# A change to a kernel

A Trainium2 kernel in raw Bass. Each change is traced through the code before it is run; then its result is given, and at the end why.

## The inputs

The reference program's inputs, by name, type and shape:

~~~text
x: float32 [64, 64, 1024]
itok_B_4_50: int32 [64]
itok_B_0_15: int32 [64]
L0_cond_A: float32 [64, 1024, 16]
L0_cond_B: float32 [64, 16, 1024]
L0_cond2_weights: float32 [16, 64, 64]
L0_ffn_W_base: float32 [1024, 1024]
L0_ffn_b_base: float32 [1024]
L0_ffn_W_router: float32 [8, 1024]
L0_ffn_A_stack: float32 [8, 16, 1024]
L0_ffn_B_stack: float32 [8, 1024, 16]
~~~

## The kernel

This version passes the check below. Parts that the changes do not touch are left out, as marked.

~~~python
from contextlib import ExitStack
import concourse.bass as bass
import numpy as np
from concourse import mybir
F32 = mybir.dt.float32
F32R = mybir.dt.float32r
I32 = mybir.dt.int32
U32 = mybir.dt.uint32
ALU = mybir.AluOpType
ACT = mybir.ActivationFunctionType
P = 128
NS, C, L = 64, 64, 1024
R = 16
E = 8
NT = NS * C // P
SPT = P // C
GS = P // R
NG = NS // GS
TPG = NT // NG
KC = L // P
Q = L // 4
H = L // 2
TR = SPT * R
STK = 3 * TR
BG = P // TR
HW = E * R + E
NCE = Q + 2
LAG = 3
U = 4
NROW = 5
NMIX = 3
RB = 3
NSEL = 5
LORA_SCALE = 2.0
TALL = P + 1 + E
SMALL = TALL + P + STK
DCOLS = 2 * NCE + 6 * Q + NCE
KCOLS = 5 * Q
def constants():
    def cos(n):
        return np.cos(2 * np.pi * (n % L) / L)
    def sin(n):
        s = np.sin(2 * np.pi * (n % L) / L)
        return np.where(n % H == 0, 0.0, s)
    i = np.arange(P)
    even = np.concatenate([2 * i, H - 2 * i])
# ... lines 47 to 60 left out
    def chunks(m):
        return [m[:P], m[P:]]
    dft = np.concatenate([*chunks(ce), *chunks(se), *chunks(co), *chunks(so), mid], axis=1)
    c = np.arange(Q)
# ... lines 65 to 78 left out
    small[:, TALL + P:] = np.tile(np.eye(TR), (BG, 3))
    return {"dft": dft.astype(np.float32), "back": back.astype(np.float32),
            "small": small.astype(np.float32)}
def build(nc, x, attn_ids, mix_ids, ad_a, ad_b, mix_w, w_base, b_base, w_router, a_stack, b_stack,
          dft, back, small, out):
    with ExitStack() as ctx:
        def sb(name, shape, dt=F32):
            return ctx.enter_context(nc.sbuf_tensor(name, shape, dt))
        y2_d = [nc.dram_tensor(f"y2_d{u}", (P * 2 * L, 1), F32, kind="Internal").ap() for u in range(U)]
# ... lines 88 to 104 left out
def tiles(nc, v):
# ... lines 106 to 110 left out
    with ExitStack() as ctx:
        def sb(name, shape, dt=F32):
            return ctx.enter_context(nc.sbuf_tensor(name, shape, dt))
        def ps(name, cols):
            return ctx.enter_context(nc.psum_tensor(name, [P, cols], F32))
        def sem(name):
            return ctx.enter_context(nc.semaphore(name))
        row = [sb(f"row{n}", [P, L]) for n in range(NROW)]
        adapter = [sb(f"adapter{k}", [STK, 2 * L], F32R) for k in range(2)]
        mix = [sb(f"mix{n}", [P, P]) for n in range(NMIX)]
        hc = sb("hc", [P, P])[:, :]
        turn = sb("turn", [P, L])
        xt = turn[:, :].rearrange("p (k c) -> p k c", k=KC)
        x2 = turn[:, :].rearrange("p (k r) -> p k r", k=KC)
        sq = turn[:, :].rearrange("p (a b h r) -> p a b h r", a=2, b=2, h=2)
        pw = [turn[:, a * 2 * 2 * P:a * 2 * 2 * P + 2 * P] for a in range(2)]
# ... lines 127 to 159 left out
        ht_lo = sb("ht_lo", [P, P], F32R)
        x2_hi = sb("x2_hi", [P, KC, P], F32R)
        x2_lo = sb("x2_lo", [P, KC, P], F32R)
        r1 = sb("r1", [P, L])
        a_raw = r1[:, :].rearrange("p (s j r) -> p s j r", s=GS, j=KC)
        at = r1
        r2 = sb("r2", [P, 2 * (H + 1)])
        a_perm = r2[:, 0:L].rearrange("p (j c) -> p j c", j=KC)
# ... lines 168 to 174 left out
        g_lo = sb("g_lo", [P, 2, L], F32R)
        t_ps, x_ps, o_ps = ps("t_ps", L), ps("x_ps", L), ps("o_ps", L)
        h_ps, c_ps = ps("h_ps", 512), ps("c_ps", 512)
        ht_ps = h_ps[:, 256:256 + P]
# ... lines 179 to 189 left out
        b_in = sem("b_in")
        row_in = [sem(f"row_in{n}") for n in range(NROW)]
        mix_in = [sem(f"mix_in{n}") for n in range(NMIX)]
        adapter_in = [sem(f"adapter_in{k}") for k in range(2)]
        y_saved = sem("y_saved")
        rolled_in = [sem(f"rolled_in{n}") for n in range(RB)]
        out_saved = [sem(f"out_saved{n}") for n in range(NROW)]
        bst_side = sem("bst_side")
        st_ps = sem("st_ps")
# ... lines 199 to 224 left out
        corr_mm = sem("corr_mm")
        x2_mm = sem("x2_mm")
        h_mm = sem("h_mm")
        ht_mm = sem("ht_mm")
# ... lines 229 to 237 left out
        ht_h = sem("ht_h")
        x2_f = sem("x2_f")
        x2_h = sem("x2_h")
        bx_out = sem("bx_out")
        s_lo = sem("s_lo")
# ... lines 243 to 248 left out
        ht_l = sem("ht_l")
        x2_l = sem("x2_l")
        out_add = sem("out_add")
        cleared = sem("cleared")
# ... lines 253 to 255 left out
        TOPS, RS, FS = 15, 9, 6
        SUMS = NSEL + 1
        a_st, r_st = row[3], row[1]
        b_st = row[2][:, :].rearrange("p (e j r) -> p e j r", e=E, j=KC)
        b_side = bias[:, :].rearrange("p (j c) -> p j c", j=KC)
        back_st, mid_st = y, eo[:, 1:3, :].rearrange("p a c -> p (a c)")
        s_low0 = ht_lo[0:TR, :]
        w_buf = [rolled[0], rolled[1], rolled[2], row[4], row[3], row[4], row[3], bias]
        FILL = 3
        def slots(slot, first):
            for s in range(first, NT + LAG):
                slot(s, s % U, s // U)
        def folds_1(eng, g):
            eng.wait_ge(at_out, 2 * g + 2)
            fwd, rev = at[:, 1:H], at[:, L - 1:H:-1]
            eng.tensor_tensor(fold1[:, 0, 1:H], fwd, rev, ALU.add).then_inc(f1, 1)
            eng.tensor_tensor(fold1[:, 1, 1:H], fwd, rev, ALU.subtract).then_inc(f1, 1)
            eng.tensor_copy(fold1[:, 0, 0:H + 1:H], at[:, 0:H + 1:H]).then_inc(f1, 1)
        def folds_2(eng, g):
            eng.wait_ge(f1, 3 * g + 3)
            if g > 0:
                eng.wait_ge(bt_ps, g)
            s, d = fold1[:, 0, :], fold1[:, 1, :]
            eng.tensor_tensor(fold2[:, 0, :], s[:, 0:Q], s[:, H:Q:-1], ALU.add).then_inc(f2, 1)
            eng.tensor_tensor(fold2[:, 1, :], s[:, 0:Q], s[:, H:Q:-1], ALU.subtract).then_inc(f2, 1)
            eng.tensor_tensor(fold2[:, 2, 1:Q], d[:, 1:Q], d[:, H - 1:Q:-1], ALU.subtract).then_inc(f2, 1)
            eng.tensor_tensor(fold2[:, 3, 1:Q], d[:, 1:Q], d[:, H - 1:Q:-1], ALU.add).then_inc(f2, 1)
            eng.tensor_copy(fold2[:, 2:4, 0:1], fold1[:, :, Q:Q + 1]).then_inc(f2, 1)
        def has_attn(s):
            return s < NT
        def has(t):
            return 0 <= t < NT
        def has_group(g):
            return g < NG
        def adapter_loads(u, i):
            return (i * (U // 2) + u // 2 + u % 2) * 48
        def load_w(eng, m):
            eng.dma_start(w_buf[m][:, :], v["w_base"].rearrange("(m p) i -> m p i", p=P)[m]).then_inc(w_in[m], 16)
        @blk.sync
        def _(sp):
            x_t = x.rearrange("(t b) c l -> t (b c) l", b=SPT)
            out_t = out.rearrange("(t b) c l -> t (b c) l", b=SPT)
            a_src = v["ad_a"].rearrange("n (p j) r -> n p (j r)", p=P)
            a_dst = r1[:, :].rearrange("p (s f) -> p s f", s=GS)
            def sample_id(n, most):
                return sp.value_load(ids[0:1, bass.ds(n, 1)], min_val=0, max_val=most)
            def sample_a(s, n):
                sp.dma_start(a_dst[:, s, :], a_src[bass.ds(n, 1)].rearrange("o p f -> (o p) f")).then_inc(a_in, 16)
            def sample_b(s, n, dst=b_raw):
                sp.dma_start(dst[s * R:(s + 1) * R, :],
                             v["ad_b"][bass.ds(n, 1)].rearrange("o r l -> (o r) l")).then_inc(b_in, 16)
            def load_a(g):
                for s in range(GS):
                    n = sample_id(g * GS + s, NS - 1)
                    if s == 0:
                        sp.wait_ge(g_h, 2 * g)
                        sp.wait_ge(g_lo_at, g)
                        sp.wait_ge(f1, 3 * g)
                    sample_a(s, n)
            def load_b(g):
                for s in range(GS):
                    n = sample_id(g * GS + s, NS - 1)
                    if s == 0:
                        sp.wait_ge(ft_ps, g + 1)
                    sample_b(s, n)
            def load_row(t):
                n = t % NROW
                if t >= NROW:
                    sp.wait_ge(out_saved[n], t // NROW * 16)
                elif t == 1:
                    sp.wait_ge(st_ps, 1)
# ... lines 327 to 330 left out
                elif t == 4:
                    sp.wait_ge(w_ps, 12)
                sp.dma_start(row[n][:, :], x_t[t]).then_inc(row_in[n], 16)
            def load_adapter(t, u, i):
                if u == (1 if i == 0 else 0):
                    sp.wait_ge(g_h, 2 * i + 2)
                    sp.wait_ge(g_lo_at, i + 1)
                    sp.wait_ge(g_lo_sp, i + 1)
                if t >= 3:
                    sp.wait_ge(y_mm, t - 1)
                k = u % 2
                for n, src in enumerate((g_hi, g_lo, g_hi)):
                    sp.dma_start(adapter[k][n * TR:(n + 1) * TR, :].bitcast(F32),
                                 src[u * TR:(u + 1) * TR, :, :].bitcast(F32).rearrange("p a l -> p (a l)")
                                 ).then_inc(adapter_in[k], 16)
            def load_mix(t):
                if t >= NMIX:
                    sp.wait_ge(x2_mm, 2 * (t - NMIX) + 2)
                to = mix[t % NMIX]
                for b in range(SPT):
                    n = sample_id(t * SPT + b + NS, v["mix_w"].shape[0] - 1)
                    sp.dma_start(to[b * C:(b + 1) * C, b * C:(b + 1) * C],
                                 v["mix_w"][bass.ds(n, 1)].rearrange("o c d -> (o c) d")
                                 ).then_inc(mix_in[t % NMIX], 16)
            def slot(s, u, i):
                un, in_ = (u + 1) % U, i + (u + 1) // U
                if has_attn(s + 1):
                    load_adapter(s + 1, un, in_)
                    load_row(s + 1)
                if u == 3 and has_group(i + 2):
                    load_a(i + 2)
                if u == 2 and has_group(i + 1):
                    load_b(i + 1)
                t = s - LAG
                if has(t):
                    sp.wait_ge(out_add, t + 1)
                    sp.dma_start(out_t[t], row[t % NROW][:, :]).then_inc(out_saved[t % NROW], 16)
                if has_attn(s + 1):
                    load_mix(s + 1)
# ... lines 370 to 378 left out
            for s in range(GS):
                sample_b(s, first[s] if s < half else sample_id(s, NS - 1), row[4])
            load_w(sp, 0)
            sp.dma_start(row[2][:, :].rearrange("p (e f) -> p e f", e=E),
                         v["b_stack"].rearrange("e (p j) r -> p e (j r)", p=P)).then_inc(st_in, 16)
            sp.dma_start(a_st[:, :], v["a_stack"].rearrange("e r d -> (e r) d")).then_inc(st_in, 16)
# ... lines 385 to 417 left out
            slots(slot, FILL)
            for n in range(NROW):
                sp.wait_ge(out_saved[n], 16 * len(range(n, NT, NROW)))
        @blk.tensor
        def _(pe):
            def three(dst, pairs, start, stop):
                n, last = 0, None
                todo = [(a, b) for (ah, al), (bh, bl) in pairs for a, b in ((ah, bh), (ah, bl), (al, bh))]
                for a, b in todo:
                    last = pe.matmul(dst, a, b, start=start and n == 0, stop=stop and n == len(todo) - 1)
                    n += 1
                return last
            def transposed(dst, chunks):
                for n, src in enumerate(chunks):
                    last = pe.transpose(dst[:, n * P:(n + 1) * P], src, ident)
                return last
            def a_transposed(g):
                pe.wait_ge(a_side, g + 1)
                transposed(x_ps, [a_perm[:, j, :] for j in range(KC)]).then_inc(at_ps, 1)
            def fold_transposed(g):
                pe.wait_ge(f2, 5 * g + 5)
                transposed(x_ps, [fold2[:, j // 2, (j % 2) * P:(j % 2 + 1) * P] for j in range(KC)]
                           ).then_inc(ft_ps, 1)
            def a_spectrum(g, odd):
                if not odd:
                    pe.wait_ge(ft_out, g + 1)
                def mm(dst, c, at0, width, start=False, stop=False, rows=P):
                    return pe.matmul(dst, ft[0:rows, c, :], dft_m[0:rows, at0:at0 + width], start=start, stop=stop,
                                     skip_group_check=True)
                ev, od = x_ps[:, 0:512], x_ps[:, 512:1024]
                sines = 2 * NCE
                if not odd:
                    mm(ev[:, 0:NCE], 0, 0, NCE, start=True)
                    mm(ev[:, 0:NCE], 1, NCE, NCE)
                    mm(ev[:, 0:NCE], 4, DCOLS - NCE, NCE, rows=TR)
                    mm(ev[:, Q:2 * Q], 4, sines, Q)
                    mm(ev[:, Q:2 * Q], 5, sines + Q, Q, stop=True)
                    return
                mm(od[:, 0:Q], 2, sines + 2 * Q, Q, start=True)
                mm(od[:, 0:Q], 3, sines + 3 * Q, Q)
                mm(od[:, Q:2 * Q], 6, sines + 4 * Q, Q)
                mm(od[:, Q:2 * Q], 7, sines + 5 * Q, Q, stop=True).then_inc(sp_ps, 1)
            def spectrum0():
                pe.wait_ge(g_h, 2)
                pe.wait_ge(g_lo_at, 1)
                pe.wait_ge(g_lo_sp, 1)
                pe.wait_ge(s_lo, 1)
                for c in range(KC):
                    cols = slice(c * P, (c + 1) * P)
                    last = three(t_ps[:, cols], [((g_hi[0:TR, 1, cols], g_lo[0:TR, 1, cols]),
                                                  (s_t[0:TR, :], s_low0))], True, True)
                last.then_inc(spec_mm, 1)
            def adapter_out0():
                pe.wait_ge(sq_out, 1)
                for h in range(2):
                    cols = slice(h * 512, (h + 1) * 512)
                    last = three(t_ps[:, cols], [((s_t[0:TR, :], s_low0),
                                                  (g_hi[0:TR, 0, cols], g_lo[0:TR, 0, cols]))], True, True)
                last.then_inc(y_mm, 1)
            def b_transposed(g, src=b_raw, dst=x_ps):
                pe.wait_ge(b_in, (g + 1) * 16 * GS)
                transposed(dst, [src[:, j * P:(j + 1) * P] for j in range(KC)]).then_inc(bt_ps, 1)
            def x_transposed(s, half):
                rows = row[s % NROW]
                if half == 0:
                    pe.wait_ge(row_in[s % NROW], (s // NROW + 1) * 16)
                    if s > 0:
                        pe.wait_ge(y_free, s)
                for c in range(4 * half, 4 * half + 4):
                    last = pe.transpose(t_ps[:, c * P:(c + 1) * P], rows[:, c * P:(c + 1) * P], ident)
                last.then_inc(xt_ps, 1)
            def b_times_x(s, u, i):
                if u == 0:
                    pe.wait_ge(bt_out, i + 1)
                for c in range(KC):
                    if c % 4 == 0:
                        pe.wait_ge(xt_out, 2 * s + 1 + c // 4)
                    q = c % BG
                    last = pe.matmul(bx_ps[q * TR:(q + 1) * TR, :], bt[:, c, u * TR:(u + 1) * TR], xt[:, c, :],
                                     start=c < BG, stop=c >= KC - BG)
                last.then_inc(bx_mm, 1)
            def bx_repeated(s):
                pe.wait_ge(bx_out, s + 1)
                pe.matmul(s_ps, repeat, bx, start=True, stop=True).then_inc(s_mm, 1)
            def spectrum(s, u, i):
                pe.wait_ge(adapter_in[u % 2], adapter_loads(u, i))
                pe.wait_ge(s_lo, s + 1)
                pe.wait_ge(xt_out, 2 * s + 2)
                for c in range(KC):
                    last = pe.matmul(t_ps[:, c * P:(c + 1) * P], adapter[u % 2][:, L + c * P:L + (c + 1) * P],
                                     s_t[:, :], start=True, stop=True)
                last.then_inc(spec_mm, 1)
            def adapter_out(s, u):
                pe.wait_ge(sq_out, s + 1)
                for h in range(2):
                    last = pe.matmul(t_ps[:, h * 512:(h + 1) * 512], s_t[:, :],
                                     adapter[u % 2][:, h * 512:(h + 1) * 512], start=True, stop=True)
                last.then_inc(y_mm, 1)
            def correlation(s):
                if s > 0:
                    pe.wait_ge(top_step, TOPS * (s - 1) + 2)
                pe.wait_ge(eo_h, s + 1)
                pe.wait_ge(eo_l, s + 1)
                def pair(n):
                    return (eo_hi[:, n, :], eo_lo[:, n, :]), (back_hi[:, n, :], back_lo[:, n, :])
                three(c_ps[:, 0:Q], [pair(2), pair(3)], True, True)
                three(c_ps[:, Q:2 * Q], [pair(0), pair(1)], True, False)
                pe.matmul(c_ps[:, Q:2 * Q], eo_hi[:, 4, :], back_hi[:, 4, :], start=False, stop=False)
                pe.matmul(c_ps[:, Q:2 * Q], eo_lo[:, 4, :], back_hi[:, 4, :], start=False, stop=True
                          ).then_inc(corr_mm, 1)
            def mixed(t):
                pe.wait_ge(mix_in[t % NMIX], (t // NMIX + 1) * 32)
                pe.wait_ge(sum_step, SUMS * t + SUMS)
                for c in range(KC):
                    last = pe.matmul(x_ps[:, c * P:(c + 1) * P], row[t % NROW][:, c * P:(c + 1) * P], mix[t % NMIX][:, :],
                                     start=True, stop=True)
                    if c % 4 == 3:
                        last.then_inc(x2_mm, 1)
            def project(t):
                if t > 0:
                    pe.wait_ge(ht_l, t)
                for c in range(KC):
                    if c % 4 == 0:
                        pe.wait_ge(x2_f, 2 * t + 1 + c // 4)
                    last = pe.matmul(h_ps[:, 0:HW], x2[:, c, :], aw[:, c, :], start=c == 0, stop=c == KC - 1)
                last.then_inc(h_mm, 1)
            def h_transposed(t):
                pe.wait_ge(hc_out, t + 1)
                pe.transpose(ht_ps, hc, ident).then_inc(ht_mm, 1)
            def base(t, c):
                if c % 4 == 0:
                    pe.wait_ge(x2_l, 2 * t + 1 + c // 4)
                if c == 0 and t > 0:
                    pe.wait_ge(out_add, t)
                for h in range(2):
                    cols = slice(h * 512, (h + 1) * 512)
                    three(o_ps[:, cols], [((x2_hi[:, c, :], x2_lo[:, c, :]),
                                           (wt_hi[:, c, cols], wt_lo[:, c, cols]))], c == 0, False)
            def experts(t):
                pe.wait_ge(ht_l, t + 1)
                for h in range(2):
                    cols = slice(h * 512, (h + 1) * 512)
                    last = three(o_ps[:, cols], [((ht_hi[:, :], ht_lo[:, :]), (bs_hi[:, cols], bs_lo[:, cols]))],
                                 False, True)
                last.then_inc(out_mm, 1)
            def w_transposed(m):
                pe.wait_ge(w_in[m], 16)
                for h in range(2):
                    if m > 0:
                        pe.wait_ge(w_l, 2 * m - 1 + h)
                    for k in range(4 * h, 4 * h + 4):
                        last = pe.transpose(o_ps[:, k * P:(k + 1) * P], w_buf[m][:, k * P:(k + 1) * P], ident)
                    last.then_inc(w_ps, 1)
            def aw_transposed():
                pe.wait_ge(st_in, 48)
                for k in range(KC):
                    dst = (h_ps, c_ps, o_ps)[k // 3][:, (512 if k >= 6 else 0) + k % 3 * HW:]
                    pe.transpose(dst[:, 0:P], a_st[:, k * P:(k + 1) * P], ident)
                    last = pe.transpose(dst[:, P:HW], r_st[0:E, k * P:(k + 1) * P], ident[0:E, 0:E])
                last.then_inc(st_ps, 1)
            def bs_transposed():
                pe.wait_ge(bst_side, 1)
                transposed(x_ps, [b_side[:, j, :] for j in range(KC)]).then_inc(st_ps, 1)
            def slot(s, u, i):
                t, m, g = s - LAG, s - LAG + 1, i + 1
                attn, ffn, prep = has_attn(s), has(t), has_group(g)
                if ffn:
                    project(t)
                for c in range(KC):
                    if ffn:
                        base(t, c)
                    if c == 0 and u == 2 and prep:
                        if ffn:
                            pe.wait_ge(x2_l, 2 * t + 2)
                        fold_transposed(g)
                    if c == 0 and attn:
                        x_transposed(s, 0)
                        x_transposed(s, 1)
                    if c == 2 and attn:
                        b_times_x(s, u, i)
                    if c == 2 and u == 0 and prep and ffn:
                        pe.wait_ge(x2_l, 2 * t + 2)
                    if c == 2 and u == 0 and prep:
                        a_transposed(g)
                    if c == 3 and attn:
                        bx_repeated(s)
                    if c == 3 and u == 2 and prep:
                        a_spectrum(g, False)
                    if c == 4 and attn:
                        spectrum(s, u, i)
                    if c == 4 and u == 2 and prep:
                        a_spectrum(g, True)
                    if c == 4 and u == 3 and prep:
                        b_transposed(g)
                    if c == 5 and attn:
                        adapter_out(s, u)
                    if c == 5 and ffn:
                        h_transposed(t)
                if ffn:
                    experts(t)
                if has(m):
                    if prep and u == 0:
                        pe.wait_ge(at_out, 2 * g + 2)
                    if prep and u == 2:
                        pe.wait_ge(g_h, 2 * g + 2)
                        pe.wait_ge(g_lo_sp, g + 1)
                    if prep and u == 3:
                        pe.wait_ge(bt_out, g + 1)
                    mixed(m)
                if attn:
                    correlation(s)
# ... lines 629 to 631 left out
            x_transposed(0, 1)
            b_transposed(0, row[4], o_ps)
            fold_transposed(0)
            b_times_x(0, 0, 0)
# ... lines 636 to 639 left out
            bx_repeated(0)
            a_spectrum(0, True)
            pe.wait_ge(w_l, 2)
            aw_transposed()
# ... lines 644 to 672 left out
            adapter_out(2, 2)
            a_spectrum(1, True)
            w_transposed(6)
            w_transposed(7)
# ... lines 677 to 683 left out
        def _(act):
            def copy(dst, src):
                return act.activation(dst, src, ACT.Copy)
            def flat(ap, rule):
                return ap.rearrange(rule)
            def side_by_side(dst, src):
                return copy(dst.rearrange("p j (s r) -> p j s r", s=GS), src.rearrange("p s j r -> p j s r"))
            def a_beside(g):
                act.wait_ge(a_in, (g + 1) * 16 * GS)
                if g > 0:
                    act.wait_ge(f2, 5 * g)
                side_by_side(a_perm, a_raw).then_inc(a_side, 1)
            def a_out(g):
                act.wait_ge(at_ps, g + 1)
                act.wait_ge(a_side, g + 1)
                for b in range(2):
                    copy(at[:, :].rearrange("q (p j) -> q j p", j=KC)[:, 4 * b:4 * b + 4, :],
                         x_ps[:, b * 512:(b + 1) * 512].rearrange("q (j p) -> q j p", j=4)).then_inc(at_out, 1)
            def fold_out(g):
                act.wait_ge(ft_ps, g + 1)
                copy(r2[:, 0:L], x_ps[:, :]).then_inc(ft_out, 1)
            def a_high(g, u, i):
                act.wait_ge(at_out, 2 * g + 2)
                if g > 0:
                    act.wait_ge(adapter_in[(u + 1) % 2], adapter_loads(u + 1, i))
                copy(g_hi[:, 0, :], at[:, :]).then_inc(g_h, 1)
            def spectrum_high(g):
                act.wait_ge(sp_ps, g + 1)
                copy(g_hi[:, 1, :], x_ps[:, :]).then_inc(g_h, 1)
            def b_out(g, src=x_ps):
                act.wait_ge(bt_ps, g + 1)
                copy(bt[:, :, :].rearrange("p k c -> p (k c)"), src[:, :]).then_inc(bt_out, 1)
            def w_high(m):
                for h in range(2):
                    act.wait_ge(w_ps, 2 * m + 1 + h)
                    copy(wt_hi[:, 4 * h:4 * h + 4, m * P:(m + 1) * P],
                         o_ps[:, h * 512:(h + 1) * 512].rearrange("p (k o) -> p k o", k=4)).then_inc(w_h, 1)
            def x_out(s, t):
                for h in range(2):
                    act.wait_ge(xt_ps, 2 * s + 1 + h)
                    if h == 0 and has(t):
                        act.wait_ge(h_mm, t + 1)
                    elif h == 0 and s > 0:
                        act.wait_ge(fold_step, FS * s)
                    act.activation(xt[:, 4 * h:4 * h + 4, :].rearrange("p k c -> p (k c)"),
                                   t_ps[:, h * 512:(h + 1) * 512], ACT.Copy).then_inc(xt_out, 1)
            def stack_high(s):
                act.wait_ge(s_mm, s + 1)
                if s > 0:
                    act.wait_ge(y_mm, s)
                act.activation(s_t[:, :], s_ps, ACT.Copy).then_inc(s_hi, 1)
            def exp(last):
                act.wait_ge(top_step, TOPS * last + TOPS)
                if last > 0:
                    act.wait_ge(w_step, 2 * last)
                act.activation(ex[:, :], val[:, 0:NSEL + 1], ACT.Exp, bias=neg_max[:, :],
                               accum_out=ex_sum[:, :]).then_inc(exp_out, 1)
            def square(s):
                act.wait_ge(spec_mm, s + 1)
                act.activation(turn[:, :], t_ps[:, :], ACT.Square).then_inc(sq_out, 1)
            def y_copy(s):
                act.wait_ge(y_mm, s + 1)
                if s > 0:
                    act.wait_ge(sum_step, SUMS * (s - 1) + 1)
                    act.wait_ge(y_saved, 32 * s)
                act.activation(y[:, :], t_ps[:, :], ACT.Copy).then_inc(y_out, 1)
            def y_store(s, u):
                act.wait_ge(y_out, s + 1)
                y2 = y2_d[u].rearrange("(p l) o -> p (l o)", p=P)
                for h in range(2):
                    act.dma_start(y2[:, h * L:(h + 1) * L], y[:, :]).then_inc(y_saved, 16)
                act.activation(t_ps[:, :], y[:, :], ACT.Square, accum_out=corr0[u % 2][:, :]).then_inc(y_free, 1)
            def eo_high(s):
                act.wait_ge(fold_step, FS * s + FS)
                if s > 0:
                    act.wait_ge(corr_mm, s)
                    act.wait_ge(eo_l, s)
                act.activation(eo_hi[:, :, :].rearrange("p a r -> p (a r)"),
                               eo[:, :, :].rearrange("p a r -> p (a r)"), ACT.Copy).then_inc(eo_h, 1)
            def mixed_out(m):
                for h in range(2):
                    act.wait_ge(x2_mm, 2 * m + 1 + h)
                    act.activation(x2[:, 4 * h:4 * h + 4, :].rearrange("p k r -> p (k r)"),
                                   x_ps[:, h * 512:(h + 1) * 512], ACT.Copy).then_inc(x2_f, 1)
                    act.activation(x2_hi[:, 4 * h:4 * h + 4, :].rearrange("p k r -> p (k r)"),
                                   x_ps[:, h * 512:(h + 1) * 512], ACT.Copy).then_inc(x2_h, 1)
            def slot(s, u, i):
                t, m, last, g = s - LAG, s - LAG + 1, s - 1, i + 1
                attn, prep = has_attn(s), has_group(g)
                if prep and u == 2:
                    fold_out(g)
                if attn:
                    x_out(s, t)
                if has(last):
                    exp(last)
                if has(t):
                    act.wait_ge(r_step, RS * t + 3)
                    act.activation(rex[:, :], rval[:, 0:2], ACT.Exp, bias=rneg[:, :],
                                   accum_out=rsum[:, :]).then_inc(rexp_out, 1)
                if prep and u == 0:
                    a_out(g)
                if attn:
                    stack_high(s)
                if prep and u == 2:
                    a_high(g, u, i)
                if attn:
                    square(s)
                if prep and u == 2:
                    spectrum_high(g)
                if prep and u == 3:
                    b_out(g)
                if attn:
                    y_copy(s)
                if has(t):
                    act.wait_ge(ht_mm, t + 1)
                    if t > 0:
                        act.wait_ge(out_mm, t)
                    act.activation(ht_hi[:, :], ht_ps, ACT.Copy).then_inc(ht_h, 1)
                if attn:
                    y_store(s, u)
                if attn:
                    eo_high(s)
                if has(m):
                    mixed_out(m)
                if u == 3 and has_group(g + 1):
                    a_beside(g + 1)
            act.dma_start(v["const"][:, 0:TALL], v["small"][:, 0:TALL]).then_inc(ident_in, 16)
            act.wait_ge(ids_in, 32)
            a_src = v["ad_a"].rearrange("n (p j) r -> n p (j r)", p=P)
            a_dst = r1[:, :].rearrange("p (s f) -> p s f", s=GS)
            for s in range(GS // 2, GS):
                n = act.value_load(ids[0:1, bass.ds(s, 1)], min_val=0, max_val=NS - 1)
                act.dma_start(a_dst[:, s, :], a_src[bass.ds(n, 1)].rearrange("o p f -> (o p) f")).then_inc(a_in, 16)
            act.dma_start(dft_m[:, 0:DCOLS - NCE], v["dft"][:, 0:DCOLS - NCE]).then_inc(dft_in, 16)
            act.dma_start(dft_m[0:TR, DCOLS - NCE:], v["dft"][0:TR, DCOLS - NCE:]).then_inc(dft_in, 16)
            act.dma_start(v["const"][:, TALL:SMALL], v["small"][:, TALL:SMALL]).then_inc(mask_in, 16)
            a_beside(0)
            act.dma_start(back_st[:, :], v["back"][:, 0:4 * Q]).then_inc(back_in, 16)
            act.wait_ge(cleared, 1)
            act.dma_start(mid_st, v["back"][:, 4 * Q:5 * Q]).then_inc(back_in, 16)
            a_out(0)
            a_high(0, 3, -1)
            x_out(0, -LAG)
            b_out(0, o_ps)
            fold_out(0)
            w_high(0)
            stack_high(0)
            act.wait_ge(back_in, 32)
            copy(back_hi[:, 0:4, :].rearrange("p a c -> p (a c)"), back_st[:, :]).then_inc(back_h, 1)
            copy(back_hi[:, 4, :], mid_st).then_inc(back_h, 1)
            spectrum_high(0)
# ... lines 835 to 862 left out
            copy(bs_hi[:, :].rearrange("q (p j) -> q j p", j=KC),
                 x_ps[:, :].rearrange("q (j p) -> q j p", j=KC)).then_inc(bs_h, 1)
            w_high(5)
            square(2)
# ... lines 867 to 877 left out
        def _(dve):
            def low(dst, src, hi):
                return dve.tensor_tensor(dst, src, hi.bitcast(F32), ALU.subtract)
            def top_delays(s, k):
                n = [TOPS * s]
                def step(ins, wait=True):
                    ins.then_inc(top_step, 1)
                    n[0] = n[0] + 1
                    if wait:
                        dve.wait_ge(top_step, n[0])
# ... lines 888 to 910 left out
            def weights(s):
                dve.wait_ge(exp_out, s + 1)
                dve.reciprocal(ex_inv[:, :], ex_sum[:, :]).then_inc(w_step, 1)
                dve.wait_ge(w_step, 2 * s + 1)
                if s > 0:
                    dve.wait_ge(sum_step, SUMS * s)
                dve.tensor_scalar(weight[:, :], ex[:, :], ex_inv[:, :], None, ALU.mult).then_inc(w_step, 1)
                dve.wait_ge(w_step, 2 * s + 2)
            def add_y(s):
                rows = row[s % NROW]
                dve.scalar_tensor_tensor(rows[:, :], y[:, :], weight[:, 5:6], rows[:, :],
                                         ALU.mult, ALU.add).then_inc(sum_step, 1)
            def add_rolled(s, n):
                rows, at = row[s % NROW], NSEL * s + n
                from_buffer = rolled[at % RB]
                dve.wait_ge(rolled_in[at % RB], 16 * (at // RB + 1))
                dve.wait_ge(sum_step, SUMS * s + n + 1)
                dve.scalar_tensor_tensor(rows[:, :], from_buffer[:, :], weight[:, n:n + 1], rows[:, :],
                                         ALU.mult, ALU.add).then_inc(sum_step, 1)
            def router(t, half):
                n = [RS * t + 4 * half]
                def step(ins, wait=True):
                    ins.then_inc(r_step, 1)
                    n[0] = n[0] + 1
                    if wait:
                        dve.wait_ge(r_step, n[0])
                if half == 0:
                    dve.wait_ge(h_mm, t + 1)
                    if t > 0:
                        dve.wait_ge(hc_out, t)
                    step(dve.max(rval[:, :], h_ps[:, P:HW]), False)
                    dve.wait_ge(r_step, n[0])
                    step(dve.max_index(ridx[:, :], rval[:, :], h_ps[:, P:HW]), False)
                    step(dve.tensor_scalar(rneg[:, :], rval[:, 0:1], -1.0, None, ALU.mult), True)
                    step(dve.tensor_copy(ridx_f[:, :], ridx[:, 0:2]), False)
                    return
                dve.wait_ge(rexp_out, t + 1)
                step(dve.reciprocal(rinv[:, :], rsum[:, :]))
                step(dve.tensor_scalar(rp[:, :], rex[:, :], rinv[:, :], LORA_SCALE, ALU.mult, ALU.mult))
                step(dve.tensor_scalar(comb[:, 0, :], iota8, ridx_f[:, 0:1], rp[:, 0:1], ALU.is_equal, ALU.mult),
                     False)
                step(dve.tensor_scalar(comb[:, 1, :], iota8, ridx_f[:, 1:2], rp[:, 1:2], ALU.is_equal, ALU.mult))
                step(dve.tensor_tensor(combine[:, :], comb[:, 0, :], comb[:, 1, :], ALU.add))
                dve.tensor_tensor(hc.rearrange("p (e r) -> p e r", e=E),
                                  h_ps[:, 0:P].rearrange("p (e r) -> p e r", e=E),
                                  combine[:, :].unsqueeze(2).broadcast_to([P, E, R]), ALU.mult
                                  ).then_inc(hc_out, 1)
            def bx_masked(s):
                dve.wait_ge(bx_mm, s + 1)
                if s > 0:
                    dve.wait_ge(eo_l, s)
                dve.tensor_tensor(bx, bx_ps, mask, ALU.mult).then_inc(bx_out, 1)
            def stack_low(s):
                dve.wait_ge(s_hi, s + 1)
                low(s_t[2 * TR:STK, :], s_ps[2 * TR:STK, :], s_t[2 * TR:STK, :]).then_inc(s_lo, 1)
            def spectrum_low(g):
                dve.wait_ge(g_h, 2 * g + 2)
                low(g_lo[:, 1, :], x_ps[:, :], g_hi[:, 1, :]).then_inc(g_lo_sp, 1)
            def w_low(m):
                for h in range(2):
                    dve.wait_ge(w_h, 2 * m + 1 + h)
                    low(wt_lo[:, 4 * h:4 * h + 4, m * P:(m + 1) * P],
                        o_ps[:, h * 512:(h + 1) * 512].rearrange("p (k o) -> p k o", k=4),
                        wt_hi[:, 4 * h:4 * h + 4, m * P:(m + 1) * P]).then_inc(w_l, 1)
            def eo_low(s):
                dve.wait_ge(eo_h, s + 1)
                low(eo_lo[:, :, :].rearrange("p a r -> p (a r)"), eo[:, :, :].rearrange("p a r -> p (a r)"),
                    eo_hi[:, :, :].rearrange("p a r -> p (a r)")).then_inc(eo_l, 1)
            def mixed_low(m):
                for h in range(2):
                    dve.wait_ge(x2_h, 2 * m + 1 + h)
                    low(x2_lo[:, 4 * h:4 * h + 4, :].rearrange("p k r -> p (k r)"),
                        x_ps[:, h * 512:(h + 1) * 512],
                        x2_hi[:, 4 * h:4 * h + 4, :].rearrange("p k r -> p (k r)")).then_inc(x2_l, 1)
            def slot(s, u, i):
                t, m, last, g = s - LAG, s - LAG + 1, s - 1, i + 1
                attn = has_attn(s)
                if has(last):
                    top_delays(last, last % 2)
                if has(t):
                    router(t, 0)
                if has(m):
                    add_rolled(m, 3)
                    add_rolled(m, 4)
                if attn:
                    bx_masked(s)
                if has(last):
                    weights(last)
                    add_y(last)
                if attn:
                    stack_low(s)
                if has(t):
                    router(t, 1)
                if has(last):
                    add_rolled(last, 0)
                    if u == 2 and has_group(g):
                        spectrum_low(g)
                    add_rolled(last, 1)
                if has(t):
                    dve.wait_ge(ht_h, t + 1)
                    low(ht_lo[:, :], ht_ps, ht_hi[:, :]).then_inc(ht_l, 1)
                if has(last):
                    add_rolled(last, 2)
                if attn:
                    eo_low(s)
                if has(t):
                    rows = row[t % NROW]
                    dve.wait_ge(out_mm, t + 1)
                    dve.wait_ge(biased, t + 1)
                    dve.tensor_tensor(rows[:, :], o_ps[:, :], rows[:, :], ALU.add).then_inc(out_add, 1)
                if has(m):
                    mixed_low(m)
            folds_1(dve, 0)
            folds_2(dve, 0)
            dve.wait_ge(g_h, 1)
            low(g_lo[:, 0, :], at[:, :], g_hi[:, 0, :]).then_inc(g_lo_at, 1)
            dve.wait_ge(mask_in, 16)
            bx_masked(0)
            w_low(0)
            dve.wait_ge(s_hi, 1)
            low(s_low0, s_ps[0:TR, :], s_t[0:TR, :]).then_inc(s_lo, 1)
            dve.wait_ge(back_h, 1)
            spectrum_low(0)
            low(back_lo[:, :, :].rearrange("p a c -> p (a c)"), back_st[:, :],
                back_hi[:, 0:4, :].rearrange("p a c -> p (a c)")).then_inc(back_l, 1)
            w_low(1)
            w_low(2)
            eo_low(0)
            bx_masked(1)
            stack_low(1)
            folds_1(dve, 1)
            folds_2(dve, 1)
            dve.wait_ge(ident_in, 16)
            top_delays(0, 0)
            weights(0)
            add_y(0)
            w_low(3)
            add_rolled(0, 0)
            w_low(4)
# ... lines 1050 to 1054 left out
            dve.wait_ge(bs_h, 1)
            low(bs_lo[:, :].rearrange("q (p j) -> q j p", j=KC), x_ps[:, :].rearrange("q (j p) -> q j p", j=KC),
                bs_hi[:, :].rearrange("q (p j) -> q j p", j=KC)).then_inc(bs_l, 1)
            add_rolled(0, 2)
# ... lines 1059 to 1073 left out
        def _(pool):
            for n in range(NMIX):
                pool.memset(mix[n][:, :], 0.0)
            pool.memset(eo[:, 4, :], 0.0).then_inc(cleared, 1)
            def a_low(g):
                pool.wait_ge(g_h, 2 * g + 1)
                pool.tensor_tensor(g_lo[:, 0, :], at[:, :], g_hi[:, 0, :].bitcast(F32), ALU.subtract
                                   ).then_inc(g_lo_at, 1)
            def bias_added(t):
                rows = row[t % NROW]
                pool.wait_ge(x2_mm, 2 * t + 2)
                pool.tensor_tensor(rows[:, :], rows[:, :], bias[:, :], ALU.add).then_inc(biased, 1)
            def gather(s, u, ns):
                for n in ns:
                    at = NSEL * s + n
                    if n == 0:
                        pool.wait_ge(top_step, TOPS * s + 5)
# ... lines 1091 to 1093 left out
                    if n == 3:
                        pool.wait_ge(top_step, TOPS * s + 11)
                    if at >= RB:
                        added, of = (at - RB) // NSEL, (at - RB) % NSEL
                        pool.wait_ge(sum_step, SUMS * added + of + 2)
                    pool.indirect_dma_start(out=rolled[at % RB][:, :], out_offset=None, in_=y2_d[u],
                                            in_offset=bass.IndirectOffsetOnAxis(ap=off[s % 2][:, n:n + 1], axis=0)
                                            ).then_inc(rolled_in[at % RB], 16)
            def powers(s):
                n = [FS * s]
                def step(ins, wait=True):
                    ins.then_inc(fold_step, 1)
                    n[0] = n[0] + 1
                    if wait:
                        pool.wait_ge(fold_step, n[0])
# ... lines 1109 to 1121 left out
            def slot(s, u, i):
                t, last, g = s - LAG, s - 1, i + 1
                if has(last):
                    gather(last, (u - 1) % U, range(3))
                if has(t):
                    bias_added(t)
                if has_attn(s):
                    powers(s)
                if has(last):
                    gather(last, (u - 1) % U, range(3, NSEL))
                if u == 0 and has_group(g):
                    folds_1(pool, g)
                if u == 1 and has_group(g):
                    folds_2(pool, g)
                if u == 2 and has_group(g):
                    a_low(g)
# ... lines 1138 to 1147 left out
_INS = ["x", "itok_B_4_50", "itok_B_0_15", "L0_cond_A", "L0_cond_B", "L0_cond2_weights", "L0_ffn_W_base",
        "L0_ffn_b_base", "L0_ffn_W_router", "L0_ffn_A_stack", "L0_ffn_B_stack"]
def kernel(**inputs):
    import concourse.bacc as bacc
    from concourse.bass_utils import run_bass_kernel_spmd as run
    nc = bacc.Bacc("TRN2", target_bir_lowering=False, num_devices=1)
    arrays = {f"in_{name}": np.ascontiguousarray(inputs[name]) for name in _INS}
    arrays.update({f"const_{name}": a for name, a in constants().items()})
    args = [nc.dram_tensor(name, a.shape, mybir.dt.from_np(a.dtype), kind="ExternalInput").ap()
            for name, a in arrays.items()]
    args.append(nc.dram_tensor("out", (NS, C, L), F32, kind="ExternalOutput").ap())
    build(nc, *args)
    return run(nc, [arrays], core_ids=[0]).results[0]["out"]
~~~

## The check

Each version is built for the chip and then run in the instruction-level simulator with its race detector on. The run must end, and the outputs must be finite and agree with the reference within bounds. A version can fail by a data race, a semaphore race, a deadlock, NaN or inf, wrong values, a read of memory that it has not written, or a refusal by the build. The simulator fills memory that was never written with NaN and refuses most reads of bytes that still belong to an earlier tile. The race detector takes semaphore waits and drains, with what follows from them, as order. Queue order serves between TensorE's matmuls and transposes, except in the row-tile case below; on another engine it does not order a compute instruction's write after an earlier compute instruction's read, whatever the distance. It also counts as data races, when nothing orders them, two engines on one PSUM bank and 32-partition quadrant, reads included; two matmuls from different row tiles of one tiling mode into one bank and quadrant; and two Pool instructions in which different Q7 cores both read or both write the same 16 partitions, the cores being counted from each operand's start partition. A wait on an engine's compute instruction covers its earlier compute instructions. Most reads of SBUF or PSUM bytes last written under another tensor's name are refused, padding included.

## Change 1, to the kernel above

~~~diff
--- before.py
+++ after.py
@@ -528,11 +528,16 @@
             def mixed(t):
                 pe.wait_ge(mix_in[t % NMIX], (t // NMIX + 1) * 32)
                 pe.wait_ge(sum_step, SUMS * t + SUMS)
+                rows, w = row[t % NROW], mix[t % NMIX]
+                def sample(b, c):
+                    at, r = c * P + b * C, slice(b * C, (b + 1) * C)
+                    return pe.matmul(x_ps[:, at:at + C], rows[r, c * P:(c + 1) * P], w[r, b * C:(b + 1) * C],
+                                     start=True, stop=True)
                 for c in range(KC):
-                    last = pe.matmul(x_ps[:, c * P:(c + 1) * P], row[t % NROW][:, c * P:(c + 1) * P], mix[t % NMIX][:, :],
-                                     start=True, stop=True)
-                    if c % 4 == 3:
-                        last.then_inc(x2_mm, 1)
+                    last = sample(0, c)
+                    also = sample(1, (c + KC // 2) % KC)
+                last.then_inc(x2_mm, 1)
+                also.then_inc(x2_mm, 1)
             def project(t):
                 if t > 0:
                     pe.wait_ge(ht_l, t)
@@ -761,8 +766,8 @@
                 act.activation(eo_hi[:, :, :].rearrange("p a r -> p (a r)"),
                                eo[:, :, :].rearrange("p a r -> p (a r)"), ACT.Copy).then_inc(eo_h, 1)
             def mixed_out(m):
+                act.wait_ge(x2_mm, 2 * m + 2)
                 for h in range(2):
-                    act.wait_ge(x2_mm, 2 * m + 1 + h)
                     act.activation(x2[:, 4 * h:4 * h + 4, :].rearrange("p k r -> p (k r)"),
                                    x_ps[:, h * 512:(h + 1) * 512], ACT.Copy).then_inc(x2_f, 1)
                     act.activation(x2_hi[:, 4 * h:4 * h + 4, :].rearrange("p k r -> p (k r)"),
~~~

### Trace

1. The diff, hunk by hunk.
 - `mixed(t)`, matmuls: eight matmuls per tile become sixteen. `sample(b, c)` contracts over partitions `b*64:(b+1)*64` of `row[t % NROW]` and `mix[t % NMIX]`, and writes 64 columns of `x_ps` starting at `c*128 + b*64`.
 - `mixed(t)`, order: sample 0 goes through c = 0..7, and sample 1 through (c+4)%8. The two `x2_mm` increments move from c = 3 and c = 7 to the last `sample(0, ...)` and the last `sample(1, ...)`.
 - `mixed_out(m)`: the waits at `2m+1` and `2m+2` become one wait at `2m+2` before both halves.

2. Shapes and legality. The stationary operand `rows[r, c*P:(c+1)*P]` is [64, 128] and the moving operand `w[r, b*C:(b+1)*C]` is [64, 64], so the output is [128, 64]. `x_ps[:, at:at+C]` has exactly that shape. Both inputs start on partition 0 for b=0 and on partition 64 for b=1, so the row tile follows from them at 0 or 64. The output starts on partition 0 and covers all four quadrants. All operands are F32 SBUF inputs with a PSUM output. Each write is 256 bytes inside one bank: the largest `at` is 7*128+64 = 960, ending at 1024. Nothing here is illegal.

3. Does the arithmetic still match? The old product used the whole `mix` tile. `load_mix` fills only the blocks `to[b*C:(b+1)*C, b*C:(b+1)*C]`, and `pool.memset(mix[n][:, :], 0.0)` zeroes the rest, so output column b*64+d gets only sample b's 64 rows. The new `w[r, b*C:(b+1)*C]` is that diagonal block, written by the DMA before the `mix_in` wait of 32 per tile. Every output column of each 128-column block is written: b=0 gives c*128..c*128+63, and b=1 gives c*128+64..c*128+127. The sums are the same.

4. Does `start=True` on every matmul destroy a neighbour? By the Trainium skill on PSUM, `first_mm` clears written bits over the bank and the quadrants written, but not data. Each output is a complete sum made by one matmul and nothing accumulates later in `mixed`, so the cleared bits cost no value.

5. The increments. In the last trip, c=7, `last = sample(0, 7)` and `also = sample(1, 3)`. For tile t, `x2_mm` goes from 2t to 2t+2 with one increment from each row tile. Which one arrives first does not matter if no reader waits at 2t+1. The printed readers are `mixed_out` at `2*m + 2`, `bias_added` at `2*t + 2` and `load_mix` at `2*(t-NMIX)+2`. All need both increments. Each increment sits on the last matmul of its own row tile, so together they cover all sixteen. The `2m+1` reader is gone with the second hunk. The waits stay reachable: two increments per tile, as before. No semaphore ambiguity or deadlock comes from this.

6. The consumers. ACT reads bank 0 (columns 0..511) and bank 1 (512..1023) after the wait at 2m+2, and both banks are complete then. The former early read of bank 0, while TensorE wrote bank 1, no longer occurs. `mixed_low` on DVE waits `x2_h`, which follows ACT's copy of the same half. While DVE reads bank 0 of half 0, ACT works on bank 1 of half 1. This side holds.

7. Now the banks inside `mixed`. `x_ps` is 1024 fp32 columns, hence two banks: blocks c=0..3 are bank 0, and c=4..7 are bank 1. The issue order, for t=0:
 - c=0: S0 block 0 in bank 0; S1 block 4 in bank 1.
 - c=1: S0 block 1 in bank 0; S1 block 5 in bank 1.
 - c=2: S0 block 2 in bank 0; S1 block 6 in bank 1.
 - c=3: S0 block 3 in bank 0; S1 block 7 in bank 1.
 - c=4: S0 block 4 in bank 1; S1 block 0 in bank 0.
 - c=5..7: S0 blocks 5..7 in bank 1; S1 blocks 1..3 in bank 0.
 Within one trip the two row tiles are in different banks, which is what the rotation by `KC // 2` gives.

8. What about the crossing between c=3 and c=4? `sample(1, 7)` writes columns 960..1023 in bank 1, quadrants 0-3, from row tile 64. The very next matmul is `sample(0, 4)`, which writes columns 512..575 in bank 1, quadrants 0-3, from row tile 0. Both have K=64 and M=128, so they are in one tiling mode. `sample(1, 0)` after it writes bank 0 from row tile 64, where `sample(0, 3)` from row tile 0 wrote two instructions earlier.

9. Does anything order those pairs? The only waits in `mixed` are `mix_in` and `sum_step` ahead of the loop; the loop holds neither a wait nor a drain. The `x2_mm` increments come at the end, and PE waits on none of them here. The remaining candidate is queue order, which under the check does not serve across row tiles. The Trainium skill on PSUM says the same of the chip: two TensorE writes from different row tiles of one tiling mode into one bank and quadrant raise the collision, and software has to order them. Disjoint columns do not help, since the rule is by bank and quadrant. Matmul completion in program order does not keep the two from overlapping, because tiles of different row groups run concurrently.

10. Could `sample(0, 4)` be ordered through its own row tile? It follows `sample(0, 3)` there, but `sample(1, 7)` was issued after `sample(0, 3)` on the other row tile, so that chain does not cover it. All of `sample(1, 4..7)` against `sample(0, 4..7)` in bank 1, and `sample(0, 0..3)` against `sample(1, 0..3)` in bank 0, are therefore unordered. This holds for every tile, on every schedule.

11. Neighbours on PE. `correlation(s)` after `mixed(m)` writes `c_ps` with full-height operands. `experts(t)` before it writes `o_ps`. The earlier `x_ps` users, such as `a_transposed` and `b_transposed`, contract over 128 rows (one matmul of `a_spectrum` over `TR` = 32), and the slot puts waits on their copies (`at_out`, `g_h`, `bt_out`) before `mixed`. No second fault shows there. The prologue calls of `mixed` are in left-out lines, but the slot calls in the main loop are printed and are enough.

12. Weighing. Values, counts, shapes and consumers hold. The bank exchange at c=4 puts two row tiles of one mode into the same bank and quadrants with no wait between. It would be met in the first `mixed` call, before any other effect. The forecast is a data race of the PSUM bank kind.

Verdict before the run: it fails with a data race (chance of passing: 6 in 100).

### Result

The version failed with a data race.

~~~text
PsumBankConflict: PSUM bank conflict (core 0): PE WRITE(x_ps) and the earlier PE WRITE(x_ps) both use PSUM bank 3, partitions 0-31, and nothing orders them: the earlier instruction is PE instruction #283 and engine PE is only synchronized with PE instructions through #267. PSUM collision: two Tensor Engine matmuls from different row tiles (stationary operands at SBUF partitions 64 and 0, tiling mode 64x128) write the same PSUM bank quadrant (partitions 0-127 and 0-127) without ordering. The PE array runs different row tiles of one tiling mode concurrently; on trn2 this is NRT error 1004 (PSUM_COLLISION) at 4 or more fp32 columns per matmul and silently wrong sums at 1-2 columns.
Prior Instruction I-3349 :  PE Matmult out=[dt.float32@x_ps_set+960:[[1024, 128], [1, 64]]] in=[dt.float32@mix0_set+8256:[[128, 64], [1, 64]], dt.float32@row0_set+66432:[[1024, 64], [1, 128]]] start_tensor_calc=True stop_tensor_calc=True tile_size=(64, 128) tile_position=(64, 0) 
Current Instruction I-3350 :  PE Matmult out=[dt.float32@x_ps_set+512:[[1024, 128], [1, 64]]] in=[dt.float32@mix0_set:[[128, 64], [1, 64]], dt.float32@row0_set+512:[[1024, 64], [1, 128]]] start_tensor_calc=True stop_tensor_calc=True tile_size=(64, 128) tile_position=(0, 0) 
~~~

## Trying a fix

Step 8 names the pair: prior output x_ps+960 at tile_position (64, 0) is sample(1, 7), and x_ps+512 at (0, 0) is sample(0, 4). Step 9 gives the missing wait. A PE wait between c = 3 and c = 4 must cover both row tiles.

~~~diff
--- before.py
+++ after.py
@@ -535,8 +535,10 @@
                                      start=True, stop=True)
                 for c in range(KC):
-                    last = sample(0, c)
-                    also = sample(1, (c + KC // 2) % KC)
-                last.then_inc(x2_mm, 1)
-                also.then_inc(x2_mm, 1)
+                    if c == KC // 2:
+                        pe.wait_ge(x2_mm, 2 * t + 1)
+                    sample(0, c)
+                    last = sample(1, (c + KC // 2) % KC)
+                    if c % 4 == 3:
+                        last.then_inc(x2_mm, 1)
             def project(t):
                 if t > 0:
~~~

The wait at 2t+1 counts sample(1, 7), which covers sample(0, 3) before it, so both banks are free when the row tiles exchange them. The second increment is issued after that wait, and each tile still adds two, so the waits at 2t+2 hold. The next mixed call is ordered by base's wait on x2_l. The remaining risks are a left-out reader at 2t+1 and prologue calls whose order is not printed; both look small. Chance of passing: 90 in 100.

The patched version passed the check.

The pass confirms that one PE wait at `2 * t + 1`, counting `sample(1, 7)`, is enough order; the patched version was not run on a chip. It cures the fault and keeps all sixteen half-height matmuls. It gives up the overlap of the two row tiles at the exchange, and `mixed_out` still waits for both increments. The forecast's remark on prologue calls of `mixed` rests on left-out lines.

## Why change 1 failed

The deciding rule, given by the message and the Trainium skill on PSUM, is that different row tiles of one mode must be ordered within a bank and quadrant. The original kernel contracted all 128 partitions in one row tile, so queue order served. A chip would be harmed: at 64 columns per matmul the message gives error 1004.

The trace in hindsight. Steps 8 and 9 decided it: the pair of matmuls and the missing order. One statement is false. Step 8 says `sample(0, 3)` wrote "two instructions earlier" than `sample(1, 0)`; the order is `sample(0, 3)`, `sample(1, 7)`, `sample(0, 4)`, `sample(1, 0)`, so it is three. The finding does not depend on it. The failing run stopped at the first pair, so it did not show the later pairs of step 10; the patched version ran past them with the wait in place, and no second fault showed.

To carry over. When a full-height matmul is split into row tiles, list the bank of every write across trip boundaries as well as within one trip, and check that each bank and quadrant is written from one row tile or that a wait or a drain that covers the earlier row tile's writes stands between.
